# A change to a kernel

A Trainium2 kernel in Tile for eight cores. Each change is traced through the code before it is run; then its result is given, and at the end why.

## The inputs

From the reference program:

~~~python
kernel_name = 'mk_sandwich_d1_jaxref_r4_043234'
_drawn_inputs = setup_float32
def setup_float32(seed: int=0):
    np.random.seed(seed)
    _w = jnp.asarray
    def _L0_attn_setup():
        import jax, jax.numpy as jnp
        import numpy as np
        D_MODEL = 256
        N_HEADS = 32
        HEAD_DIM = D_MODEL // N_HEADS
        EPS = 1e-05
        key = jax.random.key(0)
        ks = jax.random.split(key, 6)
        B, S = (2, 512)
        scale = 1.0 / np.sqrt(D_MODEL)
        return {'x': jax.random.normal(ks[0], (B, S, D_MODEL), dtype=jnp.float32), 'Wqkv_w': jax.random.normal(ks[1], (3 * D_MODEL, D_MODEL), dtype=jnp.float32) * scale, 'Wqkv_b': jax.random.normal(ks[2], (3 * D_MODEL,), dtype=jnp.float32) * 0.01, 'gn_w': jnp.ones((D_MODEL,), dtype=jnp.float32), 'gn_b': jnp.zeros((D_MODEL,), dtype=jnp.float32), 'out_w': jax.random.normal(ks[3], (D_MODEL, D_MODEL), dtype=jnp.float32) * scale, 'out_b': jax.random.normal(ks[4], (D_MODEL,), dtype=jnp.float32) * 0.01}
    _L0_attn_in = _L0_attn_setup()
    def _L0_ffn_setup():
        import jax, jax.numpy as jnp
        import numpy as np
        TOP_K = 2
        def _ffn(x, gw, uw, dw):
            return jax.nn.silu(x @ gw.T) * (x @ uw.T) @ dw.T
        key = jax.random.key(0)
        ks = jax.random.split(key, 8)
        w = lambda k, shape: jax.random.normal(k, shape, jnp.float32) * 0.02
        return dict(x=jax.random.normal(ks[0], (4, 512, 256), jnp.float32), gate_w=w(ks[1], (8, 256)), expert_gate=w(ks[2], (8, 704, 256)), expert_up=w(ks[3], (8, 704, 256)), expert_down=w(ks[4], (8, 256, 704)), shared_gate=w(ks[5], (704, 256)), shared_up=w(ks[6], (704, 256)), shared_down=w(ks[7], (256, 704)))
    _L0_ffn_in = _L0_ffn_setup()
    _d = {'L0_attn_x': _L0_attn_in['x'], 'L0_attn_Wqkv_w': _L0_attn_in['Wqkv_w'], 'L0_attn_Wqkv_b': _L0_attn_in['Wqkv_b'], 'L0_attn_gn_w': _L0_attn_in['gn_w'], 'L0_attn_gn_b': _L0_attn_in['gn_b'], 'L0_attn_out_w': _L0_attn_in['out_w'], 'L0_attn_out_b': _L0_attn_in['out_b'], 'L0_ffn_gate_w': _L0_ffn_in['gate_w'], 'L0_ffn_expert_gate': _L0_ffn_in['expert_gate'], 'L0_ffn_expert_up': _L0_ffn_in['expert_up'], 'L0_ffn_expert_down': _L0_ffn_in['expert_down'], 'L0_ffn_shared_gate': _L0_ffn_in['shared_gate'], 'L0_ffn_shared_up': _L0_ffn_in['shared_up'], 'L0_ffn_shared_down': _L0_ffn_in['shared_down']}
    _x0 = _d['L0_attn_x']
    _d['L0_attn_x'] = jax.random.normal(jax.random.fold_in(jax.random.key(0), 1), (8, 512, 256), dtype=_x0.dtype)
    del _x0
    return _d
def setup_float32(seed=0):
    import zlib
    import numpy as np
    out = dict(_drawn_inputs(seed))
    spreads = {'L0_attn_gn_w': (1.0, 0.2), 'L0_attn_gn_b': (0.0, 0.1)}
    factors = {}
    for name, (base, spread) in spreads.items():
        noise = np.random.default_rng([zlib.crc32(name.encode()), seed]).standard_normal(out[name].shape)
        drawn = base * np.exp(spread * noise) if base else spread * noise
        out[name] = jnp.asarray(drawn.astype(out[name].dtype))
    for name, factor in factors.items():
        out[name] = (out[name] * factor).astype(out[name].dtype)
    return out
def setup_inputs():
    return {k: jnp.asarray(v).astype(jnp.bfloat16) for k, v in setup_float32(0).items()}
~~~

## The kernel

This version passes the check below. Lines that stand in the diff are not repeated here, as marked.

~~~python
from concourse import mybir
import concourse.bass as bass
from concourse.libnrt import PhysicalAddress, get_dma_mask_from_physical, logical_to_physical_core_id
F32 = mybir.dt.float32
F16 = mybir.dt.float16
BF = mybir.dt.bfloat16
# ... lines 7 to 14 stand in the diff
    return {"L0_attn_x": (("core_a", "core_b", "hbm"), None, None)}
def kernel(tc, ins, outs):
    nc = tc.nc
    out = outs[0]
    x = ins["L0_attn_x"]
# ... lines 20 to 74 stand in the diff
                         pattern=[[-8, 16], [0, 8]], channel_multiplier=1)
        GP.affine_select(out=bd[:], in_=bd[:], compare_op=ALU.is_ge, fill=0.0, base=7,
                         pattern=[[8, 16], [0, 8]], channel_multiplier=-1)
        bdf = bd[:].rearrange("p a b -> p (a b)")
        bm = cst.tile([128, 128], F32, name="bm")
        GP.tensor_scalar(bm[:], bdf, 8.0, None, ALU.mult)
        ones = cst.tile([128, 128], F16, name="ones")
        GP.memset(ones[:], 1.0)
# ... lines 83 to 123 stand in the diff
            for k in range(2):
                PE.matmul(p[:], lhsT=wqkvT[:, k, 128 * b:128 * b + 128], rhs=xnT[:, k, :],
                          start=(k == 0), stop=(k == 1))
            S.activation(qT[:, b, :], p[:], AF.Identity, bias=bq[:, b:b + 1])
        M = wrk.tile([128, 2, 128], BF, name="M")
        for b in range(2):
            p = bank()
            for i in range(4):
                PE.matmul(p[:, 0:128], lhsT=kv[:, i, 128 * b:128 * b + 128],
                          rhs=kv[:, i, 256 + 128 * b:256 + 128 * b + 128], start=(i == 0), stop=(i == 3))
# ... lines 134 to 202 stand in the diff
            for k in range(2):
                PE.matmul(pl[:, 8 * i:8 * i + 8], lhsT=x2T[:, k, 128 * i:128 * i + 128], rhs=gT8[:, k, :],
                          start=(k == 0), stop=(k == 1))
        lg = wrk.tile([128, 4, 8], F32, name="lg")
        V.tensor_copy(lg[:].rearrange("p a b -> p (a b)"), pl[:, 0:32])
        mx = wrk.tile([128, 4, 8], F32, name="mx")
        mi = wrk.tile([128, 4, 8], mybir.dt.uint32, name="mi")
        for i in range(4):
            V.max(mx[:, i, :], lg[:, i, :])
            V.max_index(mi[:, i, :], mx[:, i, :], lg[:, i, :])
        mif = wrk.tile([128, 4, 2], F32, name="mif")
        V.tensor_copy(mif[:], mi[:, :, 0:2])
        mk = wrk.tile([128, 4, 8], F16, name="mk")
        mk2 = wrk.tile([128, 4, 8], F16, name="mk2")
        i8b = io8[:].unsqueeze(1).broadcast_to([128, 4, 8])
        V.tensor_tensor(mk[:], i8b, mif[:, :, 0:1].broadcast_to([128, 4, 8]), ALU.is_equal)
        V.tensor_tensor(mk2[:], i8b, mif[:, :, 1:2].broadcast_to([128, 4, 8]), ALU.is_equal)
# ... lines 220 to 235 stand in the diff
        S.activation(ex[:], ex[:], AF.Tanh, scale=0.5)
        V.tensor_scalar(en[:], ex[:], -1.0, 1.0, ALU.mult, ALU.add)
        V.reciprocal(en[:], en[:])
        V.tensor_scalar(ex[:], ex[:], 1.0, None, ALU.add)
        V.tensor_tensor(ex[:], ex[:], en[:], ALU.mult)
        Z = wrk.tile([128, 4], F32, name="Z")
        Z2 = wrk.tile([128, 4], F32, name="Z2")
        V.tensor_reduce(Z[:], ex[:], AX.X, ALU.add)
        V.tensor_tensor(ex[:], ex[:], mk[:], ALU.mult)
# ... lines 245 to 334 stand in the diff
                phys = [logical_to_physical_core_id(first + r, arm.node_id_4, trn_type="TRN2") for r in range(8)]
                me = arm.logical % 8
                if me == 0:
                    cc.wait_entry_barrier(synchronizes=[allf[:, i] for i in range(4)])
                    total = sum(bin(get_dma_mask_from_physical(phys[r], phys[0])).count("1") for r in range(1, 8))
                    for i in range(4):
                        cc.wait_inc(cc.sems[i], total, acquire=[allf[:, i]])
                        SP.dma_start(out=out[0, 128 * i:128 * i + 128, :], in_=fin[:, i, :])
                        SP.dma_start(out=out[1:8, 128 * i:128 * i + 128, :].rearrange("r p d -> p r d"),
                                     in_=allf[:, i, 1:8])
                else:
                    pa = PhysicalAddress.from_phys(phys[0], node_id=arm.node_id_4)
                    for i in range(4):
                        cc.remote_dma(allf[:, i, me], fin[:, i, :], remote_sem=cc.sems[i], pid=pa.pnc,
                                      routing_id=pa.rid,
                                      dma_engine_mask=get_dma_mask_from_physical(phys[me], phys[0]))
~~~

## The check

Each version is built for the chip and then run in the instruction-level simulator with its race detector on. The run must end, and the outputs must be finite and agree with the reference within bounds. A version can fail by a data race, a semaphore race, a deadlock, NaN or inf, wrong values, a read of memory that it has not written, or a refusal by the build. The simulator fills memory that was never written with NaN and refuses most reads of bytes that still belong to an earlier tile. Tile gives a tile its slot at its first write; tiles of one tag take their slots in the order in which the code first writes them, while other ready work may be reordered; a deadlock over slots is found when the kernel is built.

## Change 1, to the kernel above

~~~diff
--- before.py
+++ after.py
@@ -7,8 +7,11 @@
 ALU = mybir.AluOpType
 AF = mybir.ActivationFunctionType
 AX = mybir.AxisListType
+ENG = mybir.EngineType
 NE = 8
-C = 192
+R1 = 32
+R2 = 64
+C = 4 * R1 + R2
 FT = 6
 EPS = 1e-5
 def input_shard_spec():
@@ -20,55 +23,66 @@
     G8 = [list(range(8))]
     V, S, PE, GP, SP = nc.vector, nc.scalar, nc.tensor, nc.gpsimd, nc.sync
     with tc.sbuf_pool(name="cst", bufs=1) as cst, tc.sbuf_pool(name="wrk", bufs=1) as wrk, \
-            tc.sbuf_pool(name="rot", bufs=2) as rot, tc.psum_pool(name="ps", bufs=8) as ps:
-        def bank(dt=F32, n=512, name="b"):
-            return ps.tile([128, n], dt, name=name, tag="b")
+            tc.sbuf_pool(name="rot", bufs=2) as rot, tc.psum_pool(name="ps", bufs=4) as ps:
+        def bank(dt=F32, n=512, name="b", tag="b"):
+            return ps.tile([128, n], dt, name=name, tag=tag)
         xs = wrk.tile([128, 4, 256], BF, name="xs")
-        for i in range(2):
-            SP.dma_start(out=xs[:, 2 * i:2 * i + 2, :],
-                         in_=x[0, 256 * i:256 * i + 256, :].rearrange("(n p) d -> p n d", p=128))
-        bkv = cst.tile([128, 512], BF, name="bkv")
-        S.dma_start(out=bkv[:], in_=ins["L0_attn_Wqkv_b"][256:768].unsqueeze(0).broadcast_to([128, 512]))
+        for i, q in ((0, SP), (1, S)):
+            q.dma_start(out=xs[:, 2 * i:2 * i + 2, :],
+                        in_=x[0, 256 * i:256 * i + 256, :].rearrange("(n p) d -> p n d", p=128))
+        wqkvT = cst.tile([128, 2, 768], BF, name="wqkvT")
+        SP.dma_start_transpose(out=wqkvT[:], in_=ins["L0_attn_Wqkv_w"][:, :])
+        bkv = cst.tile([1, 512], BF, name="bkv")
+        S.dma_start(out=bkv[:], in_=ins["L0_attn_Wqkv_b"][256:768].unsqueeze(0))
         bq = cst.tile([128, 2], BF, name="bq")
-        S.dma_start(out=bq[:], in_=ins["L0_attn_Wqkv_b"][0:256].rearrange("(b p) -> p b", p=128),
-                    allow_slow_non_contiguous=True)
         gnw = cst.tile([128, 2], BF, name="gnw")
-        S.dma_start(out=gnw[:], in_=ins["L0_attn_gn_w"][:].rearrange("(b p) -> p b", p=128),
-                    allow_slow_non_contiguous=True)
         gnb = cst.tile([128, 2], BF, name="gnb")
-        S.dma_start(out=gnb[:], in_=ins["L0_attn_gn_b"][:].rearrange("(b p) -> p b", p=128),
-                    allow_slow_non_contiguous=True)
-        ob = cst.tile([128, 256], BF, name="ob")
-        S.dma_start(out=ob[:], in_=ins["L0_attn_out_b"][:].unsqueeze(0).broadcast_to([128, 256]))
+        for t, src in ((bq, ins["L0_attn_Wqkv_b"][0:256]), (gnw, ins["L0_attn_gn_w"][:]), (gnb, ins["L0_attn_gn_b"][:])):
+            S.dma_start(out=t[:], in_=src.rearrange("(b p) -> p b", p=128), allow_slow_non_contiguous=True)
+        ob = cst.tile([1, 256], BF, name="ob")
+        S.dma_start(out=ob[:], in_=ins["L0_attn_out_b"][:].unsqueeze(0))
         gw8 = cst.tile([8, 256], BF, name="gw8")
         S.dma_start(out=gw8[:], in_=ins["L0_ffn_gate_w"][:, :])
-        wqkvT = cst.tile([128, 2, 768], BF, name="wqkvT")
-        SP.dma_start_transpose(out=wqkvT[:], in_=ins["L0_attn_Wqkv_w"][:, :])
         woT = cst.tile([128, 2, 256], BF, name="woT")
         SP.dma_start_transpose(out=woT[:], in_=ins["L0_attn_out_w"][:, :])
+        wgus = cst.tile([128, 2, 2, 704], BF, name="wgus")
+        SP.dma_start_transpose(out=wgus[:, :, 0, :], in_=ins["L0_ffn_shared_gate"][:, :])
+        SP.dma_start_transpose(out=wgus[:, :, 1, :], in_=ins["L0_ffn_shared_up"][:, :])
+        wds = cst.tile([128, FT, 256], BF, name="wds")
+        SP.dma_start_transpose(out=wds[:, 0:5, :], in_=ins["L0_ffn_shared_down"][:, 0:640])
+        SP.dma_start_transpose(out=wds[:, 5:6, :], in_=ins["L0_ffn_shared_down"][:, 576:704])
+        eg = ins["L0_ffn_expert_gate"][:, :, :].rearrange("e f d -> (e f) d")
+        eu = ins["L0_ffn_expert_up"][:, :, :].rearrange("e f d -> (e f) d")
+        ed = ins["L0_ffn_expert_down"][:, :, :].rearrange("e d f -> (e d) f")
         wgu, wd = [], []
-        def load_ffn(g, u, d, nm):
-            a = cst.tile([128, 2, 1408], BF, name="wgu" + nm)
-            b = cst.tile([128, FT, 256], BF, name="wd" + nm)
-            SP.dma_start_transpose(out=a[:, :, 0:640], in_=g[0:640, :])
-            SP.dma_start_transpose(out=a[:, :, 640:704], in_=u[640:704, :])
-            SP.dma_start_transpose(out=a[:, :, 704:768], in_=g[640:704, :])
-            SP.dma_start_transpose(out=a[:, :, 768:1408], in_=u[0:640, :])
-            SP.dma_start_transpose(out=b[:, 0:5, :], in_=d[:, 0:640])
-            SP.dma_start_transpose(out=b[:, 5:6, :], in_=d[:, 576:704])
-            return a, b
-        wgus, wds = load_ffn(ins["L0_ffn_shared_gate"][:, :], ins["L0_ffn_shared_up"][:, :], ins["L0_ffn_shared_down"][:, :], "s")
-        for e in range(NE):
-            a, b = load_ffn(ins["L0_ffn_expert_gate"][e], ins["L0_ffn_expert_up"][e],
-                            ins["L0_ffn_expert_down"][e], str(e))
+        wdl = cst.tile([128, 1, NE * 256], BF, name="wdl")
+        for q in range(4):
+            a = cst.tile([128, 2, 2, 1408], BF, name="wgu%d" % q)
+            b = cst.tile([128, 5, 512], BF, name="wd%d" % q)
+            SP.dma_start_transpose(out=a[:, :, 0, :], in_=eg[1408 * q:1408 * q + 1408, :])
+            SP.dma_start_transpose(out=a[:, :, 1, :], in_=eu[1408 * q:1408 * q + 1408, :])
+            if q == 0:
+                SP.dma_start_transpose(out=wdl[:], in_=ed[:, 576:704])
+            SP.dma_start_transpose(out=b[:], in_=ed[512 * q:512 * q + 512, 0:640])
             wgu.append(a)
             wd.append(b)
+        zer = cst.tile([128, 512], BF, name="zer")
+        V.memset(zer[:], 0.0)
+        junk = cst.tile([128, 4], F32, name="junk")
+        epst = cst.tile([128, 1], F32, name="epst")
+        V.memset(epst[:], EPS)
+        S.activation(junk[:, 0:1], epst[:], AF.Sqrt)
+        one1 = cst.tile([1, 128], BF, name="one1")
+        V.memset(one1[:], 1.0)
+        warm = bank(name="warm")
+        for _ in range(12):
+            PE.matmul(warm[:], lhsT=zer[:, 0:128], rhs=zer[:], start=True, stop=True)
         idn = cst.tile([128, 128], F16, name="idn")
         GP.memset(idn[:], 0.0)
         GP.affine_select(out=idn[:], in_=idn[:], compare_op=ALU.not_equal, fill=1.0, base=0,
                          pattern=[[-1, 128]], channel_multiplier=1)
-        idb = cst.tile([8, 8], BF, name="idb")
-        GP.tensor_copy(idb[:], idn[0:8, 0:8])
+        idb = cst.tile([128, 128], BF, name="idb")
+        GP.tensor_copy(idb[:], idn[:])
         bd = cst.tile([128, 16, 8], F32, name="bd")
         GP.memset(bd[:], 0.125)
         GP.affine_select(out=bd[:], in_=bd[:], compare_op=ALU.is_ge, fill=0.0, base=0,
@@ -83,41 +97,53 @@
         tri = cst.tile([128, 128], F16, name="tri")
         GP.affine_select(out=tri[:], in_=ones[:], compare_op=ALU.is_ge, fill=0.0, base=0,
                          pattern=[[1, 128]], channel_multiplier=-1)
-        iot = cst.tile([128, C], F16, name="iot")
-        GP.iota(iot[:], pattern=[[1, C]], base=1, channel_multiplier=0, allow_small_or_imprecise_dtypes=True)
+        iot = cst.tile([128, R2], F16, name="iot")
+        GP.iota(iot[:], pattern=[[1, R2]], base=1, channel_multiplier=0, allow_small_or_imprecise_dtypes=True)
         io8 = cst.tile([128, 8], F32, name="io8")
         GP.iota(io8[:], pattern=[[1, 8]], base=0, channel_multiplier=0, allow_small_or_imprecise_dtypes=True)
-        epst = cst.tile([128, 1], F32, name="epst")
-        GP.memset(epst[:], EPS)
+        hs = wrk.tile([128, FT, 512], BF, name="hs")
+        GP.memset(hs[0:64, 5, :], 0.0)
+        he = []
+        for e in range(4):
+            t = wrk.tile([128, FT, C], BF, name="he%d" % e)
+            GP.memset(t[0:64, 5, :], 0.0)
+            he.append(t)
         def ln_stats(src, i, st, mv):
             V.bn_stats(st[:, i, :], src)
             V.bn_aggr(mv[:, i, :], st[:, i, :])
         def rstd_of(mv, rs):
             S.activation(rs, mv, AF.Sqrt, bias=epst[:])
             V.reciprocal(rs, rs)
+        def half(i):
+            return slice(2 * i, 2 * i + 2)
+        def transposed(dst, src, evac):
+            for hh in range(2):
+                p = bank(F16, 1024, "pT")
+                pv = p[:, 0:512].rearrange("p (k t) -> p k t", k=2)
+                for i in range(2):
+                    for k in range(2):
+                        PE.transpose(pv[:, k, 128 * i:128 * i + 128], src[:, 2 * hh + i, 128 * k:128 * k + 128], idn[:])
+                evac[hh](dst[:, :, 256 * hh:256 * hh + 256], pv)
         st1 = wrk.tile([128, 4, 6], F32, name="st1")
         mv1 = wrk.tile([128, 4, 2], F32, name="mv1")
         rs1 = wrk.tile([128, 4], F32, name="rs1")
         xn = wrk.tile([128, 4, 256], F16, name="xn")
-        for i in range(4):
-            ln_stats(xs[:, i, :], i, st1, mv1)
-        rstd_of(mv1[:, :, 1], rs1[:])
+        for hh in range(2):
+            for i in range(2 * hh, 2 * hh + 2):
+                ln_stats(xs[:, i, :], i, st1, mv1)
+            rstd_of(mv1[:, half(hh), 1], rs1[:, half(hh)])
+            for i in range(2 * hh, 2 * hh + 2):
+                V.tensor_scalar(xn[:, i, :], xs[:, i, :], mv1[:, i, 0:1], rs1[:, i:i + 1], ALU.subtract, ALU.mult)
         xnT = wrk.tile([128, 2, 512], F16, name="xnT")
-        pT = bank(F16, 1024, "pT")
-        pTv = pT[:].rearrange("p (k t) -> p k t", k=2)
-        for i in range(4):
-            V.tensor_scalar(xn[:, i, :], xs[:, i, :], mv1[:, i, 0:1], rs1[:, i:i + 1], ALU.subtract, ALU.mult)
-            for k in range(2):
-                PE.transpose(pTv[:, k, 128 * i:128 * i + 128], xn[:, i, 128 * k:128 * k + 128], idn[:])
-        V.tensor_copy(xnT[:, 0, :], pTv[:, 0, :])
-        S.copy(xnT[:, 1, :], pTv[:, 1, :])
+        transposed(xnT, xn, (S.copy, V.tensor_copy))
         kv = wrk.tile([128, 4, 512], BF, name="kv")
         for i in range(4):
-            p = bank()
+            p = bank(tag="f")
+            PE.matmul(p[:], lhsT=one1[:], rhs=bkv[:], start=True, stop=False)
             for k in range(2):
                 PE.matmul(p[:], lhsT=xnT[:, k, 128 * i:128 * i + 128], rhs=wqkvT[:, k, 256:768],
-                          start=(k == 0), stop=(k == 1))
-            V.tensor_tensor(kv[:, i, :], p[:], bkv[:], ALU.add)
+                          start=False, stop=(k == 1))
+            (S.copy if i % 2 else V.tensor_copy)(kv[:, i, :], p[:])
         qT = wrk.tile([128, 2, 512], BF, name="qT")
         for b in range(2):
             p = bank()
@@ -134,69 +160,72 @@
             V.tensor_tensor(M[:, b, :], p[:, 0:128], bm[:], ALU.mult)
         st2 = wrk.tile([128, 2, 6], F32, name="st2")
         mv2 = wrk.tile([128, 2, 2], F32, name="mv2")
+        gneg = wrk.tile([128, 2], F32, name="gneg")
+        gv = wrk.tile([128, 2], F32, name="gv")
+        gsc = wrk.tile([128, 2], F32, name="gsc")
+        gbi = wrk.tile([128, 2], F32, name="gbi")
         pc = []
         for b in range(2):
-            p = bank(name="ctx")
+            p = bank(name="ctx", tag="f")
             PE.matmul(p[:], lhsT=M[:, b, :], rhs=qT[:, b, :], start=True, stop=True)
-            V.bn_stats(st2[:, b, :], p[:])
+            pc.append(p)
+        for b in range(2):
+            c = slice(b, b + 1)
+            V.bn_stats(st2[:, b, :], pc[b][:])
             V.bn_aggr(mv2[:, b, :], st2[:, b, :])
-            pc.append(p)
-        sq = wrk.tile([128, 2], F32, name="sq")
-        V.tensor_tensor(sq[:], mv2[:, :, 0], mv2[:, :, 0], ALU.mult)
-        V.tensor_tensor(mv2[:, :, 1], mv2[:, :, 1], sq[:], ALU.add)
-        pg = bank()
-        PE.matmul(pg[:, 0:4], lhsT=bdf, rhs=mv2[:].rearrange("p a b -> p (a b)"), start=True, stop=True)
-        gs = wrk.tile([128, 2, 2], F32, name="gs")
-        V.tensor_copy(gs[:].rearrange("p a b -> p (a b)"), pg[:, 0:4])
-        gv = wrk.tile([128, 2], F32, name="gv")
-        V.tensor_tensor(sq[:], gs[:, :, 0], gs[:, :, 0], ALU.mult)
-        V.tensor_tensor(gv[:], gs[:, :, 1], sq[:], ALU.subtract)
-        V.tensor_scalar(gv[:], gv[:], 0.0, None, ALU.max)
-        grs = wrk.tile([128, 2], F32, name="grs")
-        rstd_of(gv[:], grs[:])
-        gsc = wrk.tile([128, 2], F32, name="gsc")
-        gbi = wrk.tile([128, 2], F32, name="gbi")
-        V.tensor_tensor(gsc[:], grs[:], gnw[:], ALU.mult)
-        V.tensor_tensor(gbi[:], gs[:, :, 0], gsc[:], ALU.mult)
-        V.tensor_tensor(gbi[:], gnb[:], gbi[:], ALU.subtract)
+            V.scalar_tensor_tensor(mv2[:, b, 1:2], mv2[:, b, 0:1], mv2[:, b, 0:1], mv2[:, b, 1:2], ALU.mult, ALU.add)
+            pg = bank()
+            PE.matmul(pg[:, 0:2], lhsT=bdf, rhs=mv2[:, b, :], start=True, stop=True)
+            V.tensor_scalar(gneg[:, c], pg[:, 0:1], -1.0, None, ALU.mult)
+            V.scalar_tensor_tensor(gv[:, c], gneg[:, c], gneg[:, c], pg[:, 1:2], ALU.mult, ALU.subtract)
+            V.tensor_scalar(gv[:, c], gv[:, c], -1.0, 0.0, ALU.mult, ALU.max)
+            rstd_of(gv[:, c], gv[:, c])
+            V.tensor_tensor(gsc[:, c], gv[:, c], gnw[:, c], ALU.mult)
+            V.scalar_tensor_tensor(gbi[:, c], gneg[:, c], gsc[:, c], gnb[:, c], ALU.mult, ALU.add)
         gT = wrk.tile([128, 2, 512], F16, name="gT")
-        V.tensor_scalar(gT[:, 0, :], pc[0][:], gsc[:, 0:1], gbi[:, 0:1], ALU.mult, ALU.add)
-        S.activation(gT[:, 1, :], pc[1][:], AF.Identity, bias=gbi[:, 1:2], scale=gsc[:, 1:2])
-        o = wrk.tile([128, 4, 256], F32, name="o")
+        for hh in range(2):
+            t = slice(256 * hh, 256 * hh + 256)
+            S.activation(gT[:, 0, t], pc[0][:, t], AF.Identity, bias=gbi[:, 0:1], scale=gsc[:, 0:1])
+            V.tensor_scalar(gT[:, 1, t], pc[1][:, t], gsc[:, 1:2], gbi[:, 1:2], ALU.mult, ALU.add)
         st3 = wrk.tile([128, 4, 6], F32, name="st3")
         mv3 = wrk.tile([128, 4, 2], F32, name="mv3")
         rs3 = wrk.tile([128, 4], F32, name="rs3")
-        for i in range(4):
-            p = bank()
-            for b in range(2):
-                PE.matmul(p[:, 0:256], lhsT=gT[:, b, 128 * i:128 * i + 128], rhs=woT[:, b, :],
-                          start=(b == 0), stop=(b == 1))
-            V.tensor_tensor(o[:, i, :], p[:, 0:256], ob[:], ALU.add)
-            ln_stats(o[:, i, :], i, st3, mv3)
-        rstd_of(mv3[:, :, 1], rs3[:])
         x1 = wrk.tile([128, 4, 256], F32, name="x1")
         st4 = wrk.tile([128, 4, 6], F32, name="st4")
         mv4 = wrk.tile([128, 4, 2], F32, name="mv4")
         rs4 = wrk.tile([128, 4], F32, name="rs4")
-        for i in range(4):
-            V.tensor_scalar(o[:, i, :], o[:, i, :], mv3[:, i, 0:1], rs3[:, i:i + 1], ALU.subtract, ALU.mult)
-            V.tensor_tensor(x1[:, i, :], o[:, i, :], xs[:, i, :], ALU.add)
-            ln_stats(x1[:, i, :], i, st4, mv4)
-        rstd_of(mv4[:, :, 1], rs4[:])
+        nb4 = wrk.tile([128, 4], F32, name="nb4")
         x2 = wrk.tile([128, 4, 256], F16, name="x2")
+        po = []
+        for i in range(4):
+            p = bank()
+            PE.matmul(p[:, 0:256], lhsT=one1[:], rhs=ob[:], start=True, stop=False)
+            for b in range(2):
+                PE.matmul(p[:, 0:256], lhsT=gT[:, b, 128 * i:128 * i + 128], rhs=woT[:, b, :],
+                          start=False, stop=(b == 1))
+            po.append(p)
+        for hh in range(2):
+            for i in range(2 * hh, 2 * hh + 2):
+                ln_stats(po[i][:, 0:256], i, st3, mv3)
+            rstd_of(mv3[:, half(hh), 1], rs3[:, half(hh)])
+        for hh in range(2):
+            for i in range(2 * hh, 2 * hh + 2):
+                V.scalar_tensor_tensor(x1[:, i, :], po[i][:, 0:256], rs3[:, i:i + 1], xs[:, i, :], ALU.mult, ALU.add)
+                ln_stats(x1[:, i, :], i, st4, mv4)
+            rstd_of(mv4[:, half(hh), 1], rs4[:, half(hh)])
+            V.scalar_tensor_tensor(nb4[:, half(hh)], mv4[:, half(hh), 0], -1.0, rs4[:, half(hh)], ALU.mult, ALU.mult)
+            for i in range(2 * hh, 2 * hh + 2):
+                if i % 2:
+                    S.activation(x2[:, i, :], x1[:, i, :], AF.Identity, bias=nb4[:, i:i + 1], scale=rs4[:, i:i + 1])
+                else:
+                    V.tensor_scalar(x2[:, i, :], x1[:, i, :], rs4[:, i:i + 1], nb4[:, i:i + 1], ALU.mult, ALU.add)
+        S.activation(junk[:, 1:2], rs4[:, 3:4], AF.Silu)
         x2T = wrk.tile([128, 2, 512], F16, name="x2T")
-        pT = bank(F16, 1024, "pT")
-        pTv = pT[:].rearrange("p (k t) -> p k t", k=2)
-        for i in range(4):
-            V.tensor_scalar(x2[:, i, :], x1[:, i, :], mv4[:, i, 0:1], rs4[:, i:i + 1], ALU.subtract, ALU.mult)
-            for k in range(2):
-                PE.transpose(pTv[:, k, 128 * i:128 * i + 128], x2[:, i, 128 * k:128 * k + 128], idn[:])
-        V.tensor_copy(x2T[:, 0, :], pTv[:, 0, :])
-        S.copy(x2T[:, 1, :], pTv[:, 1, :])
+        transposed(x2T, x2, (S.copy, V.tensor_copy))
         gT8 = cst.tile([128, 2, 8], BF, name="gT8")
         pgt = bank(BF, 1024, "pgt")
         for k in range(2):
-            PE.transpose(pgt[:, 8 * k:8 * k + 8], gw8[:, 128 * k:128 * k + 128], idb[:])
+            PE.transpose(pgt[:, 8 * k:8 * k + 8], gw8[:, 128 * k:128 * k + 128], idb[0:8, 0:8])
         V.tensor_copy(gT8[:].rearrange("p a b -> p (a b)"), pgt[:, 0:16])
         pl = bank(name="pl")
         for i in range(4):
@@ -220,16 +249,86 @@
         V.tensor_tensor(mk[:], mk[:], mk2[:], ALU.add)
         pr = bank(name="pr")
         prv = pr[:, 0:32].rearrange("p (a b) -> p a b", a=4)
-        PE.matmul(prv, lhsT=tri[:], rhs=mk[:], start=True, stop=False)
+        PE.matmul(prv, lhsT=tri[:], rhs=mk[:], start=True, stop=True)
+        rm = wrk.tile([128, 4, 8], F16, name="rm")
+        V.tensor_tensor(rm[:], prv, mk[:], ALU.mult)
+        mo = wrk.tile([128, 4, 8], F16, name="mo")
+        V.tensor_scalar(mo[:], rm[:], R1 + 0.5, None, ALU.is_gt)
+        pr2 = bank(name="pr2")
+        pv2 = pr2[:, 0:32].rearrange("p (a b) -> p a b", a=4)
+        PE.matmul(pv2, lhsT=tri[:], rhs=mo[:], start=True, stop=False)
         for j in range(3):
-            for i in range(j + 1, 4):
-                PE.matmul(prv[:, i, :], lhsT=ones[:], rhs=mk[:, j, :], start=False, stop=(j == 2))
-        rm = wrk.tile([128, 4, 8], F32, name="rm")
-        V.tensor_tensor(rm[:], prv, mk[:], ALU.mult)
-        P = wrk.tile([128, 4, NE, C], F16, name="P")
-        for i in range(4):
-            for e in range(NE):
-                V.tensor_scalar(P[:, i, e, :], iot[:], rm[:, i, e:e + 1], None, ALU.is_equal)
+            PE.matmul(pv2[:, j + 1:4, :], lhsT=ones[:], rhs=mo[:, j:j + 1, :].broadcast_to([128, 3 - j, 8]),
+                      start=False, stop=(j == 2))
+        P1 = wrk.tile([128, NE, 4, R1], F16, name="P1")
+        V.tensor_tensor(P1[:], iot[:, 0:R1].unsqueeze(1).unsqueeze(1).broadcast_to([128, NE, 4, R1]),
+                        rm[:].rearrange("p i e -> p e i").unsqueeze(3).broadcast_to([128, NE, 4, R1]), ALU.is_equal)
+        pm = wrk.tile([128, 4, 8], F16, name="pm")
+        V.tensor_tensor(pm[:], pv2, mo[:], ALU.mult)
+        P2 = wrk.tile([128, 4, NE, R2], F16, name="P2")
+        for i in range(4):
+            V.tensor_tensor(P2[:, i], iot[:].unsqueeze(1).broadcast_to([128, NE, R2]),
+                            pm[:, i, :].unsqueeze(2).broadcast_to([128, NE, R2]), ALU.is_equal)
+        xg = wrk.tile([128, 2, NE, C], F16, name="xg")
+        for k in range(2):
+            for hh in range(2):
+                p = bank()
+                for j in range(2):
+                    i = 2 * hh + j
+                    PE.matmul(p[:, 256 * j:256 * j + 256].rearrange("p (e r) -> p e r", e=NE),
+                              lhsT=x2[:, i, 128 * k:128 * k + 128], rhs=P1[:, :, i, :], start=True, stop=True)
+                (S.copy if hh else V.tensor_copy)(
+                    xg[:, k, :, 2 * R1 * hh:2 * R1 * hh + 2 * R1].rearrange("p e (i r) -> p i e r", i=2),
+                    p[:].rearrange("p (i e r) -> p i e r", i=2, e=NE))
+        for k in range(2):
+            p = bank()
+            for i in range(4):
+                PE.matmul(p[:], lhsT=x2[:, i, 128 * k:128 * k + 128], rhs=P2[:, i].rearrange("p e r -> p (e r)"),
+                          start=(i == 0), stop=(i == 3))
+            (S.copy if k else V.tensor_copy)(xg[:, k, :, 4 * R1:C], p[:].rearrange("p (e r) -> p e r", e=NE))
+        def gate_up(a, off, xk, n, h):
+            per = 512 // n
+            def mm(o, k, g, j):
+                PE.matmul(o, lhsT=a[:, k, g, off + 128 * j:off + 128 * j + 128], rhs=xk(k),
+                          start=(k == 0), stop=(k == 1))
+            def mixed(o):
+                for k in range(2):
+                    PE.matmul(o, lhsT=a[:, k, :, off + 640:off + 704], rhs=xk(k), start=(k == 0), stop=(k == 1))
+            groups = [list(range(j, min(j + per, 5))) for j in range(0, 5, per)]
+            for js in groups:
+                m = len(js)
+                pgp, pup = bank(name="pg", tag="f"), bank(name="pu", tag="f")
+                for g, pp in ((0, pgp), (1, pup)):
+                    for jj, j in enumerate(js):
+                        for k in range(2):
+                            mm(pp[:, jj * n:jj * n + n], k, g, j)
+                tail = m < per
+                if tail:
+                    mixed(pgp[:, m * n:m * n + n])
+                w = (m + tail) * n
+                sl = rot.tile([128, 512], BF, name="sl", bufs=3)
+                S.activation(sl[:, 0:w], pgp[:, 0:w], AF.Silu)
+                V.tensor_tensor(h[:, js[0]:js[0] + m, :],
+                                sl[:, 0:m * n].rearrange("p (a b) -> p a b", a=m),
+                                pup[:, 0:m * n].rearrange("p (a b) -> p a b", a=m), ALU.mult)
+                if tail:
+                    V.tensor_tensor(h[64:128, 5, :], sl[0:64, m * n:w], pgp[64:128, m * n:w], ALU.mult)
+            if per == 1:
+                pgp = bank(name="pg", tag="f")
+                mixed(pgp[:, 0:n])
+                sl = rot.tile([128, 512], BF, name="sl", bufs=3)
+                S.activation(sl[0:64, 0:n], pgp[0:64, 0:n], AF.Silu)
+                V.tensor_tensor(h[64:128, 5, :], sl[0:64, 0:n], pgp[64:128, 0:n], ALU.mult)
+        def wdown(e, f):
+            return wdl[:, 0, 256 * e:256 * e + 256] if f == 5 else wd[e // 2][:, f, 256 * (e % 2):256 * (e % 2) + 256]
+        ysh = wrk.tile([128, 4, 256], BF, name="ysh")
+        gate_up(wgus, 0, lambda k: x2T[:, k, :], 512, hs)
+        for i in range(4):
+            p = bank()
+            for f in range(FT):
+                PE.matmul(p[:, 0:256], lhsT=hs[:, f, 128 * i:128 * i + 128], rhs=wds[:, f, :],
+                          start=(f == 0), stop=(f == FT - 1))
+            (S.copy if i % 2 else V.tensor_copy)(ysh[:, i, :], p[:, 0:256])
         ex = wrk.tile([128, 4, 8], F32, name="ex")
         en = wrk.tile([128, 4, 8], F32, name="en")
         V.tensor_tensor(ex[:], lg[:], mx[:, :, 0:1].broadcast_to([128, 4, 8]), ALU.subtract)
@@ -245,90 +344,70 @@
         V.tensor_reduce(Z2[:], ex[:], AX.X, ALU.add)
         V.scalar_tensor_tensor(Z2[:], Z[:], 1e-20, Z2[:], ALU.mult, ALU.add)
         V.reciprocal(Z2[:], Z2[:])
-        w = wrk.tile([128, 4, 8], F32, name="w")
+        w = wrk.tile([128, 4, 8], F16, name="w")
         V.tensor_tensor(w[:], ex[:], Z2[:].unsqueeze(2).broadcast_to([128, 4, 8]), ALU.mult)
-        xg = wrk.tile([128, 2, 4, 2 * C], F16, name="xg")
-        for q in range(4):
-            for k in range(2):
-                p = bank()
-                for i in range(4):
-                    PE.matmul(p[:, 0:2 * C], lhsT=x2[:, i, 128 * k:128 * k + 128],
-                              rhs=P[:, i, 2 * q:2 * q + 2, :].rearrange("p a b -> p (a b)"),
-                              start=(i == 0), stop=(i == 3))
-                (V.tensor_copy if k == 0 else S.copy)(xg[:, k, q, :], p[:, 0:2 * C])
-        Pw = wrk.tile([128, 4, NE, C], F16, name="Pw")
-        PT = wrk.tile([128, 4, 12, 128], F16, name="PT")
-        for i in range(4):
-            for e in range(NE):
-                V.tensor_scalar(Pw[:, i, e, :], iot[:], rm[:, i, e:e + 1], w[:, i, e:e + 1], ALU.is_equal, ALU.mult)
-            SP.dma_start_transpose(out=PT[:, i, :, :], in_=Pw[:, i, :, :].rearrange("p a b -> p (a b)"))
-        def gate_up(a, xk, n, h, off):
-            per = 512 // n
-            tiles = [(0, False), (128, False), (256, False), (384, False), (512, False), (640, True)]
-            for j0 in range(0, 5, per):
-                js = list(range(j0, min(j0 + per, 5)))
-                pgp, pup = bank(name="pg"), bank(name="pu")
-                for jj, j in enumerate(js):
-                    for pp, c0 in ((pgp, 128 * j), (pup, 768 + 128 * j)):
-                        for k in range(2):
-                            PE.matmul(pp[:, jj * n:jj * n + n], lhsT=a[:, k, c0:c0 + 128], rhs=xk(k),
-                                      start=(k == 0), stop=(k == 1))
-                m = len(js)
-                sl = rot.tile([128, 512], BF, name="sl", bufs=3)
-                S.activation(sl[:, 0:m * n], pgp[:, 0:m * n], AF.Silu)
-                V.tensor_tensor(h[:, js[0]:js[0] + m, off:off + n],
-                                sl[:, 0:m * n].rearrange("p (a b) -> p a b", a=m),
-                                pup[:, 0:m * n].rearrange("p (a b) -> p a b", a=m), ALU.mult)
-            pm = bank(name="pm")
-            for k in range(2):
-                PE.matmul(pm[:, 0:n], lhsT=a[:, k, 640:768], rhs=xk(k), start=(k == 0), stop=(k == 1))
-            sl = rot.tile([128, 512], BF, name="sl", bufs=3)
-            S.activation(sl[64:128, 0:n], pm[64:128, 0:n], AF.Silu)
-            V.tensor_tensor(h[64:128, 5, off:off + n], sl[64:128, 0:n], pm[0:64, 0:n], ALU.mult)
-        hs = wrk.tile([128, FT, 512], BF, name="hs")
-        GP.memset(hs[0:64, 5, :], 0.0)
-        he = []
-        for q in range(2):
-            t = wrk.tile([128, FT, 2 * C], BF, name="he%d" % q)
-            GP.memset(t[0:64, 5, :], 0.0)
-            he.append(t)
-        ysh = wrk.tile([128, 4, 256], F32, name="ysh")
-        gate_up(wgus, lambda k: x2T[:, k, :], 512, hs, 0)
-        for i in range(4):
-            p = bank()
+        W1 = wrk.tile([128, NE, 4, R1], F16, name="W1")
+        GP.tensor_tensor(W1[:], P1[:], w[:].rearrange("p i e -> p e i").unsqueeze(3).broadcast_to([128, NE, 4, R1]), ALU.mult)
+        W2 = wrk.tile([128, 4, NE, R2], F16, name="W2")
+        GP.tensor_tensor(W2[:], P2[:], w[:].unsqueeze(3).broadcast_to([128, 4, NE, R2]), ALU.mult)
+        T1 = wrk.tile([128, NE, 128], F16, name="T1")
+        SP.dma_start_transpose(out=T1[:], in_=W1[:].rearrange("p e i r -> p (e i r)"))
+        T2 = wrk.tile([128, 16, 128], F16, name="T2")
+        SP.dma_start_transpose(out=T2[:], in_=W2[:].rearrange("p i e r -> p (i e r)"))
+        y1 = wrk.tile([128, NE, 256], BF, name="y1")
+        y2 = wrk.tile([128, 4, 256], BF, name="y2")
+        def down(e):
+            tag = "f" if e == NE - 1 else "b"
+            h = he[e % 4]
+            p = bank(tag=tag)
             for f in range(FT):
-                PE.matmul(p[:, 0:256], lhsT=hs[:, f, 128 * i:128 * i + 128], rhs=wds[:, f, :],
-                          start=(f == 0), stop=(f == FT - 1))
-            S.copy(ysh[:, i, :], p[:, 0:256])
-        y = wrk.tile([128, 12, 256], BF, name="y")
-        for q in range(4):
-            h = he[q % 2]
-            for r in range(2):
-                gate_up(wgu[2 * q + r], lambda k: xg[:, k, q, r * C:r * C + C], C, h, r * C)
-            for r in range(2):
-                for m in range(r, r + 2):
-                    p = bank()
-                    for f in range(FT):
-                        PE.matmul(p[:, 0:256], lhsT=h[:, f, 128 * m:128 * m + 128], rhs=wd[2 * q + r][:, f, :],
-                                  start=(f == 0), stop=(f == FT - 1))
-                    lo, hi = (0, 128) if m != 1 else ((0, 64) if r == 0 else (64, 128))
-                    (S.copy if r == 0 else V.tensor_copy)(y[lo:hi, 3 * q + m, :], p[lo:hi, 0:256])
+                PE.matmul(p[:, 0:256], lhsT=h[:, f, 0:128], rhs=wdown(e, f), start=(f == 0), stop=(f == FT - 1))
+            (S.copy if e % 2 else V.tensor_copy)(y1[:, e, :], p[:, 0:256])
+            if e % 2:
+                p = bank(tag=tag)
+                for f in range(FT):
+                    for r in range(2):
+                        PE.matmul(p[64 * r:64 * r + 64, 0:256], lhsT=he[(e - 1 + r) % 4][:, f, 128:C],
+                                  rhs=wdown(e - 1 + r, f), start=(f == 0), stop=(f == FT - 1))
+                V.tensor_copy(y2[:, e // 2, :], p[:, 0:256])
+        for e in range(NE):
+            gate_up(wgu[e // 2], 704 * (e % 2), lambda k: xg[:, k, e, :], C, he[e % 4])
+            if e:
+                down(e - 1)
+        down(NE - 1)
+        S.activation(junk[:, 2:3], y1[:, NE - 1, 0:1], AF.Sqrt, scale=0.0)
+        comb = [bank(name="comb") for _ in range(4)]
+        def add1(e):
+            for i in range(4):
+                PE.matmul(comb[i][:, 0:256], lhsT=T1[32 * i:32 * i + 32, e, :], rhs=y1[32 * i:32 * i + 32, e, :],
+                          start=False, stop=False)
+        def add2(q):
+            for i in range(4):
+                PE.matmul(comb[i][:, 0:256], lhsT=T2[:, 4 * i + q, :], rhs=y2[:, q, :], start=False, stop=(q == 3))
+        for i in range(4):
+            PE.matmul(comb[i][:, 0:256], lhsT=idb[:], rhs=ysh[:, i, :], start=True, stop=False)
+        for q in range(3):
+            add2(q)
+        for e in range(NE):
+            add1(e)
+        add2(3)
         st5 = wrk.tile([128, 4, 6], F32, name="st5")
         mv5 = wrk.tile([128, 4, 2], F32, name="mv5")
         rs5 = wrk.tile([128, 4], F32, name="rs5")
+        c3 = wrk.tile([128, 4], F32, name="c3")
+        V.tensor_tensor(c3[:], mv3[:, :, 0], rs3[:], ALU.mult)
+        c5 = wrk.tile([128, 4], F32, name="c5")
+        f5 = wrk.tile([128, 4, 256], F32, name="f5")
         fin = wrk.tile([128, 4, 256], BF, name="fin")
         allf = wrk.tile([128, 4, 8, 256], BF, name="allf")
-        f5 = wrk.tile([128, 4, 256], F32, name="f5")
-        for i in range(4):
-            p = bank()
-            for k in range(12):
-                PE.matmul(p[:, 0:256], lhsT=PT[:, i, k, :], rhs=y[:, k, :], start=(k == 0), stop=(k == 11))
-            V.tensor_tensor(f5[:, i, :], p[:, 0:256], ysh[:, i, :], ALU.add)
-            ln_stats(f5[:, i, :], i, st5, mv5)
-            rstd_of(mv5[:, i, 1:2], rs5[:, i:i + 1])
-            V.tensor_scalar(f5[:, i, :], f5[:, i, :], mv5[:, i, 0:1], rs5[:, i:i + 1], ALU.subtract, ALU.mult)
-            V.tensor_tensor(fin[:, i, :], f5[:, i, :], x1[:, i, :], ALU.add)
-        ENG = mybir.EngineType
+        for i in range(4):
+            c = slice(i, i + 1)
+            p = comb[i][:, 0:256]
+            ln_stats(p, i, st5, mv5)
+            rstd_of(mv5[:, i, 1:2], rs5[:, c])
+            V.scalar_tensor_tensor(c5[:, c], mv5[:, i, 0:1], rs5[:, c], c3[:, c], ALU.mult, ALU.add)
+            V.scalar_tensor_tensor(f5[:, i, :], p, rs5[:, c], x1[:, i, :], ALU.mult, ALU.add)
+            V.tensor_scalar(fin[:, i, :], f5[:, i, :], c5[:, c], None, ALU.subtract)
         with tc.collective(replica_groups=G8, shared_outs=[allf[:, i] for i in range(4)], sems=4) as cc:
             for arm in tc.SwitchCoreId([ENG.Pool, ENG.SP]):
                 first = arm.logical - arm.logical % 8
~~~

### Trace

1. The diff, hunk by hunk.
   - Constants: `R1=32`, `R2=64`, `C` still 192, `ENG` moved to module level.
   - Set-up: PSUM pool `bufs=4` with tags `b` and `f`. Bias rows `bkv`, `ob` become `[1, n]`. Weights are merged into `wgus`, `wgu[q]`, `wd[q]`, `wdl`. New tiles are `zer`, `junk`, `one1`, `warm`, with `idb` 128 wide.
   - LN1 and kv: split into halves; bias by a K=1 matmul; `hs` and four `he` zeroed early.
   - Group norm: per `b`. Output projection: `po` held in PSUM, `x1` without its mean.
   - Routing: `P1` (32 slots per block and expert), `P2` (64 overflow slots), `xg`, `gate_up`.
   - Tail: `W1`, `W2`, `T1`, `T2`, `y1`, `y2`, four `comb` banks, `c3`, `c5`.

2. PSUM space and slots. Two tags of 4 make 8 banks, and every tile is at most 2 KiB (512 F32, or 1024 two-byte), so the space fits. Can a tag wait on itself? `po` takes all four `b` slots. The earlier `b` tiles (`M`, `pg`) end in reads that need no later `b` tile. `transposed(x2T, ...)` comes after `po`, and `po[i]` ends at the `x1` line, which needs only `rs3` and `xs`. `comb` takes all four `b` slots; down(6) has ended with `V.tensor_copy`/`S.copy`, and down(7) uses `tag = "f"`. On `f`: four kv tiles, two `ctx` held until `gT`, then `pgp`/`pup` pairs. No cycle appears.

3. Bias matmuls. `PE.matmul(p[:], lhsT=one1[:], rhs=bkv[:], start=True, stop=False)` has K=1, M=128, N=512, with `one1` memset and `bkv` loaded by DMA. It writes every column first with start; the two k matmuls then add with `start=False`. `ob` works the same on 256 columns.

4. Group norm. `mv2[:, b, 1:2]` becomes mean·mean + var. `pg` holds group averages, and `gneg` = -mean. `gv` = mean² - E2, then times -1 and max 0, which is the variance. `gbi` = -mean·gsc + gnb. Each VectorE instruction has at most one PSUM tensor input. It agrees with the removed formula.

5. The missing mean in `x1`. The new `x1` is o·rs3 + xs, larger than the old by `c3` = mean3·rs3, one number per token. LN4 subtracts the row mean, so `x2` is unchanged: `nb4` = -mean4·rs4. At the end `f5` = p·rs5 + x1 and `c5` = mean5·rs5 + c3, and `fin` = f5 - c5 removes both constants. Closed by the `c5` line.

6. Ranks. `tri` is one where column ≥ row, so `prv` is an inclusive rank inside each block, 1 to 128, exact in F16. `mo` marks rank > 32.5. `pv2` adds `mo`'s inclusive rank and earlier blocks' totals: j=0 writes blocks 1..3, j=1 writes 2..3, j=2 writes 3, with shapes `[128, 3 - j, 8]` on both sides. An unrouted token has 0, and `iot` starts at 1, so it matches nothing; ranks above 32 cannot match `iot[:, 0:R1]`.

7. Capacity: can overflow exceed 64 for one expert? A block of 128 tokens gives 256 choices over 8 experts, mean 32, standard deviation near 5. Balanced overflow is about 2 per block, 8 per expert. Common logit shifts come from `gn_b` (spread 0.1) and small biases, so an expert's share should move only slightly: a mean of 37 per block would overflow about 22. Reaching 64 needs about 48 in every block. This is an estimate, but the margin is wide.

8. `P1` operands. Output `[128, 8, 4, 32]` has three free dimensions; `iot` has steps 0, 0, 1 and `rm` has 1, 8, 0. The Trainium skill's vector pages give `tensor_tensor` three 3-D patterns, and the partition is counted apart, so it fits. `W1` and `W2` on GpSimd read only SBUF.

9. `xg`. For k, hh, j: columns 256j..256j+255 of one bank, each with start and stop true. The second start clears bits, not data, and nothing accumulates further there. The copy sends (i,e,r) to column 64hh+32i+r; the overflow fills 128..191. All 192 columns of all experts are written.

10. Weights. `eg` has 5632 = 4·1408 rows; expert e is in `wgu[e // 2]` at 704·(e%2). `wd[q]` takes rows 512q, two experts of 256, f chunks 0..4. `wdl` takes f 576..703, so partition 64+j is f=640+j. All transposes are on SP, one stream, 2-byte dtypes.

11. `gate_up`. n=192: per=2, groups [0,1], [2,3], [4]. In the last, m=1 and `mixed(pgp[:, 192:384])` fills columns 192..383 before `S.activation` reads 384. n=512: per=1, five groups, no tail, then a separate mixed tile. `a[:, k, :, off + 640:off + 704]` is `[128, 2, 64]`, 128 stationary columns: gate on output partitions 0..63, up on 64..127. Is a two-dimensional stationary run legal? The operand encoding carries several step/count pairs, so hardware can hold it; whether the builder counts columns by product is not shown. Its product with `sl[0:64]` goes to `h[64:128, 5, :]`; only one input is in SBUF, so the quadrant rule for two SBUF inputs is not met. `h[0:64, 5, :]` is zero from the early memset and never overwritten.

12. `down`. y1 row 32i+r is slot r of block i. In y2 two groups interleave in one bank, at partitions 0..63 and 64..127. Does the second start break the first? The Trainium skill's PSUM page clears bits per bank and the written 32-partition quadrants, so the groups are independent. `he[e % 4]` is rewritten at e+4, after down(e) and the pair's down.

13. Combine. `T1[p, e, t]` = W1[t, 128e+p], p=32i+r, matching y1. `T2` chunk 4i+q has p=64·(e%2)+r, matching y2[:, q]. `add1` uses K=32 at partitions 0, 32, 64, 96: distinct row tiles. Do two row tiles meet in one bank? Row tile 32i writes only `comb[i]`, its own bank; the other writers there are full-height matmuls, which use every row group. The TensorE page allows starts 0/32/64/96. Sums begin with `start=True` from `idb` and end at `add2(3)`.

14. Memory and leftovers. Weights come to about 82 KiB, work tiles about 90 KiB, below 208 KiB. `junk` and `warm` are written and never read. `Sqrt` with scale 0 takes 0. `w` in `gate_up` is local. BF16 `ysh` and F16 `w` add rounding of the size already present in `y` and `Pw`.

15. No fault was followed to a failure. The riskiest new accesses are the K=32 matmuls at partition 96, closed by `T1[32 * i:32 * i + 32, e, :]` feeding only `comb[i]`, and the three-dimensional stationary operand in `mixed`, where a refusal by the build stays the main residual risk. The forecast is that the version passes.

Verdict before the run: it passes the check (chance of passing: 79 in 100).

### Result

The version was refused by the build.

~~~text
AssertionError: matmul: the stationary operand (lhsT) lowers to [[2816, 128], [704, 2], [1, 64]], which must be a [K, M] pattern with exactly one free dimension (got 3 dims including the partition dim); slice or rearrange lhsT so its free dims merge (the compiler back end: "RHS AP can only have one free dimension")
~~~

## Trying a fix

Steps 11 and 15 found it. The message's [[2816, 128], [704, 2], [1, 64]] is `a[:, k, :, off + 640:off + 704]` on `wgus`: 2 gate/up blocks, 704 apart, cannot merge with 64 columns. Each block needs its own 64-column matmul on its partition half.

~~~diff
--- before.py
+++ after.py
@@ -293,6 +293,8 @@
                           start=(k == 0), stop=(k == 1))
             def mixed(o):
-                for k in range(2):
-                    PE.matmul(o, lhsT=a[:, k, :, off + 640:off + 704], rhs=xk(k), start=(k == 0), stop=(k == 1))
+                for g in range(2):
+                    for k in range(2):
+                        PE.matmul(o[64 * g:64 * g + 64, :], lhsT=a[:, k, g, off + 640:off + 704], rhs=xk(k),
+                                  start=(k == 0), stop=(k == 1))
             groups = [list(range(j, min(j + per, 5))) for j in range(0, 5, per)]
             for js in groups:
~~~

With `g` fixed, the stationary operand is one run of 64 columns, and gate and up still land on partitions 0..63 and 64..127. Their starts touch different quadrants, and earlier columns of the bank are complete. The patch adds two matmuls per mixed tile and no memory. The build stopped at the first mixed tile, so `down`, the K=32 matmuls at partition 96 and the tail remain untested; they carry most of the risk. Chance of passing: 79 in 100.

The patched version passed the check.

The pass confirms that the build takes one run of 64 stationary columns per half, and that `down`, the K=32 matmuls at partition 96 and the tail hold in the simulator; the patched version was not run on a chip. The patch cures the fault. It gives up the single 128-column operand: four matmuls per mixed tile replace two. Another place to mend is the weight layout, with the two halves loaded side by side.

## Why change 1 failed

The build's message gives the rule: `lhsT` must be a `[K, M]` pattern whose free dims merge into exactly one. Steps between runs are what count, not the total of 128 columns. Before the change, `load_ffn` put `u[640:704, :]` and `g[640:704, :]` in adjacent columns, so `a[:, k, 640:768]` was one run. The expert tiles would break the rule too, since their halves lie 1408 apart.

On a chip. The build refuses this version, so no program exists and nothing reaches a chip.

The trace in hindsight. Step 11 picked out the very operand and asked "Is a two-dimensional stationary run legal?". It then argued that "The operand encoding carries several step/count pairs, so hardware can hold it" and moved on. A general operand encoding was taken as permission for the stationary operand, although the step itself said that the builder's rule was not shown. Step 15 named the refusal only as residual risk. The removed `load_ffn` was a warning: it placed the last 64 columns of up and gate side by side, which made the mixed `lhsT` one contiguous run.

Step 11 was right on the placement of gate and up on the two partition halves, and step 12 had already reasoned that starts in different quadrants of one bank are independent. The patched version rests on both.

Step 14's total for the work tiles was a little low. The weights alone are 5632 + 3072 bytes per partition for the shared expert, 4·(11264 + 5120) for the experts and 4096 for `wdl`: 78336 bytes. `wqkvT` with `woT` adds 4096, which gives about 80 KiB, near the step's 82. The work tiles, `rot` included, come to roughly 96 KiB against its 90. The sum still fits.

To carry over. When a change re-lays weights, write out the step and count of every `lhsT` slice: by this builder's message, its free dimensions must merge into one, so two runs of several adjacent columns with a gap between them are refused.
